# AdaLN block: causal Taylor-feature attention and eight-expert routed feed-forward layer

A Trainium2 kernel in raw Bass, and a series of changes to it. Each change is traced through the code, then its result is given.

Each engine runs its own program, and hand-placed semaphores order all of them. Normalisation, attention and router logits run in units of four 128-token tiles; a threshold search then picks `CAP` = 512 tokens for each of eight experts, so `CT` is 4 column tiles. For each expert gpsimd gathers rows into the ring `xg`, PE transposes them and runs two matmul layers, and the second layer's product goes to PSUM banks 4 and 5. The vector engine adds the bias into `o_b` (counted by `s_ob`), multiplies by probability and gate into a ring of `o_sb` buffers (counted by `s_o`), and gpsimd adds these to `out` by indirect DMA. Every scatter DMA adds 16 to `s_sc`, so one expert adds 64, and `scatter(e)` starts only when all earlier scatters have landed.

## The inputs

The reference program's inputs, by name, type and shape:

~~~text
L0_attn_hidden_states: float32 [16, 256, 128]
L0_attn_Wq: float32 [256, 128]
L0_attn_Wk: float32 [256, 128]
L0_attn_Wv: float32 [128, 128]
L0_attn_Wo: float32 [128, 128]
L0_ffn_Ws: float32 [128, 8]
L0_ffn_bs: float32 [8]
L0_ffn_W1: float32 [8, 128, 512]
L0_ffn_b1: float32 [8, 512]
L0_ffn_W2: float32 [8, 512, 128]
L0_ffn_b2: float32 [8, 128]
L0_c: float32 [16, 128]
L0_wmod: float32 [128, 768]
~~~

## The kernel

This version passes the check below. Parts that the changes do not touch are left out, as marked.

~~~python
import concourse.bass as bass
from concourse import mybir
from contextlib import ExitStack
def adaln_block_kernel(
    nc: bass.Bass,
    x: bass.AP,
    wqk: bass.AP,
    wv: bass.AP,
    wo: bass.AP,
    ws: bass.AP,
    bs: bass.AP,
    w1: bass.AP,
    b1: bass.AP,
    w2: bass.AP,
    b2: bass.AP,
    c: bass.AP,
    wmod: bass.AP,
    out: bass.AP,
):
    fp32 = mybir.dt.float32
    bf16 = mybir.dt.bfloat16
    fp16 = mybir.dt.float16
    i32 = mybir.dt.int32
    u32 = mybir.dt.uint32
    ALU = mybir.AluOpType
    ACT = mybir.ActivationFunctionType
    AX = mybir.AxisListType
    P = 128
    NTOK, D = x.shape
    NB = c.shape[0]
    SEQ = NTOK // NB
    NT = NTOK // P
    HD = 8
    PAIRS = D // HD // 2
    FD = 16
    UT = 4
    UTOK = UT * P
    UNITS = NT // UT
    BK = 64
    NE = ws.shape[1]
    F = w1.shape[2]
    FC = F // P
    CAP = NTOK // NE
    CT = CAP // P
    EPS_LN = 1e-5
    EPS_DEN = 2e-12
    ROW = 2 * D + NE
    NC = 8
    NXG = 5
    NOB = 3
    NACT = 1024
    SHIFTS = [27, 24, 21, 18, 15, 12, 9, 6, 3, 0]
    COL0, COL3, COL1 = 0, 256, 320
    WH = 260
    W2 = 132
    rows = nc.dram_tensor("token_rows", (NTOK, ROW), fp32).ap()
    modrow = nc.dram_tensor("mod_rows", (3, NB * D), fp32).ap()
    ctx = ExitStack()
    with ctx:
        def sb(name, shape, dt):
            return ctx.enter_context(nc.sbuf_tensor(name, shape, dt))
        def sem(name):
            return ctx.enter_context(nc.semaphore(name))
        xall = sb("xall", [P, NT, D], fp32)
        b1_sb = sb("b1_sb", [P, NE, FC], fp32)
        b2_sb = sb("b2_sb", [P, NE, D], fp32)
        bs_sb = sb("bs_sb", [P, NE], fp32)
        ws_sb = sb("ws_sb", [P, NE], fp32)
# ... lines 69 to 89 left out
        HALF = 2 * 16 * UTOK // 2
        q_sb = [[area_f[:, (2 * p + g) * UTOK:(2 * p + g + 1) * UTOK] for g in range(2)] for p in range(2)]
        k_bd = [[area_f[:, 4 * UTOK + (2 * p + g) * 2 * UTOK:4 * UTOK + (2 * p + g + 1) * 2 * UTOK]
                 .rearrange("p (b a k) -> p b a k", b=UTOK // BK, a=2) for g in range(2)] for p in range(2)]
        wmod_sb = area_f[:, HALF:HALF + 6 * D]
        taken = [HALF + 6 * D]
        def small(n):
            at = taken[0]
            taken[0] += n * D
            v = area_f[0:NB, at:at + n * D]
            return v if n == 1 else v.rearrange("b (n d) -> b n d", n=n)
        c_sb, c_exp, c_den, c_sig, c_silu = (small(1) for _ in range(5))
        mod_sb, g_sign, g_mag, modout = small(6), small(2), small(2), small(4)
        iota_i = area_f[:, taken[0]:taken[0] + CT + CAP].bitcast(i32)
        own2 = area_f[:, taken[0] + CT + CAP:taken[0] + CT + CAP + P].rearrange("p (h e c) -> p h e c", h=2, e=NE)
        area_b = area[:, :, :, :].rearrange("p a h t -> p (a h t)")
        p_all = area_f[:, 0:NTOK // 2]
        p_odd = area_f[:, NTOK // 2:NTOK // 2 + NACT]
        pr_rep = area_f[:, NTOK:NTOK + NTOK // 2].rearrange("p (t e c) -> p t e c", t=NT, e=NE)
        hits = area_b[:, 4 * NTOK - NTOK // 2:4 * NTOK]
        signs = area_b[:, 3 * NTOK:3 * NTOK + NACT]
        xg = [area_f[:, HALF + n * CT * ROW:HALF + (n + 1) * CT * ROW].rearrange("p (j r) -> p j r", j=CT)
              for n in range(NXG - 1)]
        xg.append(area_f[:, 0:CT * ROW].rearrange("p (j r) -> p j r", j=CT))
        at = HALF + (NXG - 1) * CT * ROW
        g_sb = area_f[:, at:at + FC * CAP].rearrange("p (k s) -> p k s", k=FC)
        at += FC * CAP
        x_t = [area_f[:, at + n * CAP:at + (n + 1) * CAP] for n in range(2)]
        at += 2 * CAP
        o_b = area_f[:, at:at + CT * D].rearrange("p (j d) -> p j d", j=CT)
        w1_sb = xall[:, :, :].rearrange("p t d -> p (t d)").rearrange("p (e f) -> p e f", e=NE)
        w2_sb = modb[:, 0:2, :, :].rearrange("p a b d -> p (a b d)").rearrange("p (e k d) -> p e k d", e=NE, k=FC)
        v_bd = [sb(f"v_bd{p}", [P, UTOK // BK, PAIRS, 32], fp32) for p in range(2)]
        wgt = [sb(f"wgt{p}", [P, 4, 2, WH], fp32) for p in range(2)]
        wgt2 = [sb(f"wgt2{p}", [P, 4, 2, W2], fp32) for p in range(2)]
        head_i = sb("head_i", [P, 1], i32)
        head_odd = sb("head_odd", [P, 1], i32)
        head_m = sb("head_m", [P, 2], fp32)
        csum = sb("csum", [P, 4], fp32)
        xc1 = sb("xc1", [P, UT, D], fp32)
# ... lines 130 to 169 left out
        blk32 = sb("blk32", [P, P], bf16)
        before32 = sb("before32", [P, P], bf16)
        upto = sb("upto", [P, P], bf16)
        after = sb("after", [P, P], bf16)
        slot = sb("slot", [P, CT], fp32)
        slot_i = sb("slot_i", [P, CAP], mybir.dt.int16)
        pick = sb("pick", [P, 2, 4, 2 * NT + 1], bf16)
        pick_t = sb("pick_t", [P, 4, P], bf16)
        n_tile = sb("n_tile", [P, 4], bf16)
        first = sb("first", [P, 4], fp32)
        begun = sb("begun", [P, 4, CAP], bf16)
        low = sb("low", [P, 2, CT, P], bf16)
        inside = sb("inside", [P, NE, CT], fp32)
        tok_i = sb("tok_i", [P, NE, CT], i32)
        idx = sb("idx", [P, NE, CT], i32)
        o_sb = [sb(f"o_sb{n}", [P, CT, D], fp32) for n in range(NOB)]
        ps = ctx.enter_context(nc.psum_tensor("ps", [P, 8, 512], fp32))
        B_F2, B_PV, B_FR, B_PO = 4, 5, 6, 7
        T_BANK = 0
        SLOT_BANK = [6, 0, 1, 2, 3, 7, 4, 5]
        s_x = sem("x_loaded")
        s_x1t = sem("second_unit_loaded")
        s_wa = sem("projection_weights_loaded")
        s_wb = sem("output_weights_loaded")
        s_wf = sem("ffn_weights_loaded")
        s_c = sem("cond_loaded")
        s_k0 = sem("consts_zeroed")
        s_const = sem("consts_ready")
        s_vz = sem("v_zeroed")
        s_vinit = sem("v_ones_ready")
        s_mod = [sem(f"mod_step{n}") for n in range(13)]
# ... lines 201 to 269 left out
        s_dl = sem("delta_ready")
        s_bs = sem("base_ready")
        s_ts = sem("threshold_selected")
        s_thp = sem("threshold_psum")
        s_pick = sem("picked")
        s_ptk = sem("pick_t_psum")
        s_nt = sem("tile_counts_ready")
        s_pkt = sem("pick_t_ready")
        s_fp = sem("first_psum")
        s_first = sem("first_ready")
        s_beg = sem("begun_ready")
        s_sl = sem("slots_psum")
        s_in = sem("inside_ready")
        s_tok = sem("token_ready")
        s_idx = sem("index_ready")
        s_xg = [sem(f"gathered{n}") for n in range(NXG)]
        s_xtp = sem("x_t_psum")
        s_xt = sem("x_t_ready")
        s_h1 = sem("hidden_psum")
        s_g = sem("gelu_ready")
        s_op = sem("expert_psum")
        s_ob = sem("expert_biased")
        s_o = sem("expert_ready")
        s_sc = sem("scattered")
        NX = 3
        def wait(eng, s, v):
            if isinstance(v, int) and v <= 0:
                return
            eng.wait_ge(s, v)
        def units(eng, unit):
            unit(0, 0, True, False)
            unit(1, 1, False, False)
            with eng.Fori(0, (UNITS - 4) // 2) as it:
                for par in (0, 1):
                    unit(it * 2 + (2 + par), par, False, False)
            unit(UNITS - 2, 0, False, False)
            unit(UNITS - 1, 1, False, True)
        s_turn = sem("turn")
        def alone(eng):
            eng.sem_inc(s_turn, 1)
        block = ctx.enter_context(nc.Block())
        @block.sync
        def _(eng):
            eng.dma_start(c_sb[:, :], c).then_inc(s_c, 16)
            for bb in range(2):
                eng.sem_inc(s_x1o[bb], 16)
                eng.sem_inc(s_h2o[bb], 16)
            xv = x.rearrange("(t p) d -> p t d", p=P)
            eng.dma_start(xall[:, 0:UT, :], xv[:, 0:UT, :]).then_inc(s_x, 16)
            eng.dma_start(wmod_sb, wmod).then_inc(s_mod[10], 16)
            eng.dma_start(wqk_sb[:, :, :], wqk.rearrange("p (g m) -> p g m", g=4)).then_inc(s_wa, 16)
            eng.dma_start(wv_sb[:, :, :], wv.rearrange("p (a m) -> p a m", a=2)).then_inc(s_wa, 16)
            eng.dma_start(xall[:, UT:2 * UT, :], xv[:, UT:2 * UT, :]).then_inc(s_x1t, 16)
            eng.dma_start(wo_sb[:, :], wo).then_inc(s_wb, 16)
            eng.dma_start(ws_sb[:, :], ws).then_inc(s_wb, 16)
            eng.dma_start(bs_sb[:, :], bs.unsqueeze(0).broadcast_to([P, NE])).then_inc(s_wb, 16)
            eng.wait_ge(s_x, 16)
            for n in range(NX - 1):
                t0, t1 = (2 * UT + k * (NT - 2 * UT) // (NX - 1) for k in (n, n + 1))
                eng.dma_start(xall[:, t0:t1, :], xv[:, t0:t1, :]).then_inc(s_x, 16)
            eng.wait_ge(s_mod[9], 1)
            for n in range(3):
                eng.dma_start(modrow[n, :].rearrange("(b d) -> b d", b=NB), modout[:, n, :])\
                   .then_inc(s_modst, 16)
            eng.wait_ge(s_modst, 48)
            for n, t in enumerate((ga_sb, cb_sb, sb_sb)):
                eng.dma_start(t[:, :, :].rearrange("p b d -> p (b d)"),
                              modrow[n, :].unsqueeze(0).broadcast_to([P, NB * D])).then_inc(s_bc, 16)
            def store_x1(v, bb, last=False):
                if last:
                    eng.wait_ge(s_x1l, 1)
                else:
                    eng.wait_ge(s_x1, 2 * v + bb + 2)
                eng.dma_start(out[bass.ds((v * 2 + bb) * SEQ, SEQ), :].rearrange("(t p) d -> p t d", p=P),
                              x1[bb][:, :, :]).then_inc(s_x1o[bb], 16)
            def store_h2(v, bb, last=False):
                if last:
                    eng.wait_ge(s_h2l, 1)
                else:
                    eng.wait_ge(s_h2, 2 * v + bb + 1)
                eng.dma_start(rows[bass.ds((v * 2 + bb) * SEQ, SEQ), 0:D].rearrange("(t p) d -> p t d", p=P),
                              h2[bb][:, :, :]).then_inc(s_h2o[bb], 16)
            def unit(u, par, first, last):
                if not first:
                    for bb in range(2):
                        store_x1(u - 1, bb)
                        store_h2(u - 1, bb)
            units(eng, unit)
            for bb in range(2):
                store_x1(UNITS - 1, bb, bb == 1)
                store_h2(UNITS - 1, bb, bb == 1)
            eng.dma_start(w1_sb, w1.rearrange("e p f -> p e f")).then_inc(s_wf, 16)
            for e in range(NE):
                eng.dma_start(w2_sb[:, e, :, :], w2[e, :, :].rearrange("(k p) d -> p k d", p=P)).then_inc(s_wf, 16)
            eng.wait_ge(s_pte, 1)
            with nc.allow_non_contiguous_dma(reason="eight probabilities a token"):
                eng.dma_start(rows[:, 2 * D:ROW].rearrange("(t p) e -> p t e", p=P), pr_te[:, :, :]).then_inc(s_pro, 16)
        @block.gpsimd
        def _(eng):
            eng.sem_inc(s_x1, 1)
            eng.sem_inc(s_h2c, 1)
            nc.gpsimd.iota(head_i[:, :], pattern=[[0, 1]], base=0, channel_multiplier=1).then_inc(s_hi, 1)
            nc.gpsimd.memset(ident[:, :], 0.0).then_inc(s_k0, 1)
            nc.gpsimd.memset(ones_f[:, :], 1.0)
            nc.gpsimd.memset(mask[:, :, :], 1.0).then_inc(s_k0, 1)
# ... lines 375 to 387 left out
            eng.dma_start(b2_sb[:, :, :].rearrange("p e d -> p (e d)"),
                          b2.rearrange("e d -> (e d)").unsqueeze(0).broadcast_to([P, NE * D])).then_inc(s_bias, 16)
            def routing_constants():
                nc.gpsimd.memset(own2[:, :, :, :], 1.0)
# ... lines 392 to 419 left out
                nc.gpsimd.tensor_tensor(own[:, :].rearrange("p (e c) -> p e c", e=NE), own2[:, 0, :, :], own2[:, 1, :, :],
                                        ALU.add)
                nc.gpsimd.tensor_tensor(fold[:, :], ident[:, 0:P // 2], ident[:, P // 2:P], ALU.add).then_inc(s_ci, 1)
                eng.wait_ge(s_ci, 3)
                nc.gpsimd.tensor_scalar(fold_s[:, :], fold[:, :], -0.5, None, ALU.mult)
                nc.gpsimd.affine_select(out=before32[:, :], in_=blk32[:, :], compare_op=ALU.is_gt, fill=0.0, base=0,
                                        pattern=[[1, P]], channel_multiplier=-1).then_inc(s_cb, 1)
            def rstd(n, s_mo, s_ve, s_rs, mom, vare, rs):
                cols = vare.shape[1]
                eng.wait_ge(s_mo, n + 1)
                alone(eng)
                nc.gpsimd.tensor_scalar(vare, mom[:, :, 1], EPS_LN, None, ALU.add).then_inc(s_ve, 1)
                eng.wait_ge(s_ve, n + 1)
                nc.gpsimd.tensor_tensor(rs, vare, half_neg[:, 0:cols], ALU.pow).then_inc(s_rs, 1)
            def rstd1_of(n, par):
                rstd(n, s_mo1, s_ve1, s_rs1, mom1[par], vare1[:, :], rstd1[par][:, :])
            def rstd2_of(v, bb):
                rstd(2 * v + bb, s_mo2, s_ve2, s_rs2, mom2, vare2[:, :], rstd2[:, :])
            def residual_add(v, bb):
                eng.wait_ge(s_x1o[bb], 16 * v + 16)
                eng.wait_ge(s_ga, 2 * v + bb + 1)
                t0 = v * UT + 2 * bb
                nc.gpsimd.tensor_tensor(x1[bb][:, :, :], gated[:, :, :], xall[:, bass.ds(t0, 2), :], ALU.add)\
                    .then_inc(s_x1, 1)
            def modulate2(v, bb):
# ... lines 445 to 448 left out
                nc.gpsimd.tensor_tensor(h2c[:, :, :], xn2[:, :, :],
                                        cb_sb[:, bass.ds(b, 1), :].broadcast_to([P, 2, D]), ALU.mult).then_inc(s_h2c, 1)
                eng.wait_ge(s_h2c, n + 2)
                nc.gpsimd.tensor_tensor(h2[bb][:, :, :], h2c[:, :, :],
                                        sb_sb[:, bass.ds(b, 1), :].broadcast_to([P, 2, D]), ALU.add).then_inc(s_h2, 1)
            def normalise1(u, par):
                eng.wait_ge(s_rs1, u + 1)
# ... lines 456 to 478 left out
                    residual_add(v, 1)
                    modulate2(v, 0)
                    rstd2_of(v, 1)
                    modulate2(v, 1)
                if not (isinstance(u, int) and u >= UNITS - 2):
                    rstd1_of(u + 2, par)
            units(eng, unit)
            v = UNITS - 1
            residual_add(v, 0)
            rstd2_of(v, 0)
            modulate2(v, 0)
            rstd2_of(v, 1)
            eng.wait_ge(s_gbk, 1)
            eng.dma_start(rows[:, D:2 * D].rearrange("(b n) d -> b n d", b=NB),
                          gb_mod[:, :].unsqueeze(1).broadcast_to([NB, SEQ, D])).then_inc(s_gbrow, 16)
            def gather(e, j0=0, j1=CT):
                if j0 == 0:
                    eng.wait_ge(s_idx, e + 1)
                    if e >= NXG:
                        eng.wait_ge(s_o, CT * (e - NXG + 1))
                for j in range(j0, j1):
                    eng.indirect_dma_start(out=xg[e % NXG][:, j, :], out_offset=None, in_=rows[:, :],
                                           in_offset=bass.IndirectOffsetOnAxis(ap=idx[:, e, j:j + 1].bitcast(u32), axis=0))\
                       .then_inc(s_xg[e % NXG], 16)
            def scatter(e):
                if e:
                    eng.wait_ge(s_sc, 16 * CT * e)
                for j in range(CT):
                    eng.wait_ge(s_o, CT * e + j + 1)
                    eng.indirect_dma_start(out=out[:, :],
                                           out_offset=bass.IndirectOffsetOnAxis(ap=idx[:, e, j:j + 1].bitcast(u32), axis=0),
                                           in_=o_sb[e % NOB][:, j, :], in_offset=None, compute_op=ALU.add)\
                       .then_inc(s_sc, 16)
            for bb in range(2):
                eng.wait_ge(s_x1o[bb], 16 * UNITS + 16)
                eng.wait_ge(s_h2o[bb], 16 * UNITS + 16)
            eng.wait_ge(s_gbrow, 16)
            eng.wait_ge(s_pro, 16)
            for e in range(NXG):
                gather(e)
            scatter(0)
            gather(5, 0, 2)
            scatter(1)
            gather(5, 2, 4)
            scatter(2)
            gather(6, 0, 2)
            scatter(3)
            gather(6, 2, 4)
            scatter(4)
            gather(7, 0, 2)
            scatter(5)
            gather(7, 2, 4)
            scatter(6)
            scatter(7)
            eng.wait_ge(s_sc, 16 * CT * NE)
        @block.scalar
        def _(eng):
            eng.wait_ge(s_c, 16)
            nc.scalar.activation(c_exp[:, :], c_sb[:, :], ACT.Exp, scale=-1.0).then_inc(s_mod[0], 1)
            eng.wait_ge(s_const, 1)
            for p in range(2):
                k = nc.scalar.activation(v_bd[p][:, :, :, :].rearrange("p j r d -> p (j r d)")
                                         .rearrange("p (a b) -> p a b", b=P),
                                         ones_f[:, :].unsqueeze(1).broadcast_to([P, 16, P]), ACT.Copy, scale=0.0)
            k.then_inc(s_vz, 1)
            def q_copy(u, g, par):
                eng.wait_ge(s_qp, 2 * u + g + 1)
                nc.scalar.activation(q_sb[par][g], ps[:, B_FR if g else B_F2, :], ACT.Copy).then_inc(s_q, 1)
            def k_copy(u, par):
                eng.wait_ge(s_kp, 2 * u + 1)
                eng.wait_ge(s_hm, 3)
                src = ps[:, B_FR, :].rearrange("p (b k) -> p b k", k=BK)
                for h in range(2):
                    k = nc.scalar.activation(k_bd[par][0][:, :, h, :], src, ACT.Copy, scale=head_m[:, h:h + 1])
                k.then_inc(s_k[0], 1)
            def modulate1(u):
                eng.wait_ge(s_htp, u + 1)
                for bb in range(2):
                    b = u * 2 + bb
                    k = nc.scalar.activation(h_t[:, bb * SEQ:(bb + 1) * SEQ], ps[:, B_FR, bb * SEQ:(bb + 1) * SEQ],
                                             ACT.Identity, scale=ca_t[:, bass.ds(b, 1)], bias=sa_t[:, bass.ds(b, 1)])
                k.then_inc(s_ht, 1)
            def v_copies(u, par):
                eng.wait_ge(s_vp, u + 1)
                for rows_of, at in ((slice(BK, P), HD + 1), (slice(0, BK), 0)):
                    k = nc.scalar.activation(v_bd[par][rows_of, :, :, at:at + HD].rearrange("p j r d -> p (j r) d"),
                                             ps[rows_of, B_F2, :].rearrange("p (a d) -> p a d", d=HD), ACT.Copy)
                k.then_inc(s_v, 1)
            def square(u, qd, bb, half):
                eng.wait_ge(s_scp, 6 * u + 3 * qd + bb + 2)
                wait(eng, s_pv, 4 * u + 2 * qd + bb - 1)
                k = nc.scalar.activation(wgt[bb][:, 2 * half:2 * half + 2, :, 0:256],
                                         ps[:, 2 * half:2 * half + 2, :].rearrange("p c (a q) -> p c a q", a=2),
                                         ACT.Square, scale=0.25, bias=1.0)
                if half:
                    k.then_inc(s_sq, 1)
            def square2(u, qd):
                eng.wait_ge(s_scp, 6 * u + 3 * qd + 1)
                wait(eng, s_pv, 4 * u + 2 * qd - 2)
                nc.scalar.activation(wgt2[qd][:, :, :, 0:2 * BK],
                                     ps[:, 0:4, 0:4 * BK].rearrange("p c (b q) -> p c b q", b=2),
                                     ACT.Square, scale=0.25, bias=1.0).then_inc(s_sq, 1)
            def h2_copy(v, bb, bank=B_PO):
                eng.wait_ge(s_h2p, 2 * v + bb + 1)
                nc.scalar.activation(h2_t[:, :], ps[:, bank, 0:SEQ], ACT.Copy).then_inc(s_h2t, 1)
# ... lines 584 to 621 left out
            nc.scalar.activation(pr_rep[:, NT // 2:NT, :, :],
                                 pr[:, :, NT // 2:NT].rearrange("p e t -> p t e").unsqueeze(3)
                                 .broadcast_to([P, NT // 2, NE, NC]), ACT.Copy).then_inc(s_rep[1], 1)
            nc.scalar.activation(pr_te[:, :, :].rearrange("p t e -> p e t"), pr[:, :, :], ACT.Copy).then_inc(s_pte, 1)
            for n in range(2, 4):
# ... lines 627 to 646 left out
        def _(eng):
            eng.sem_inc(s_lg, 1)
            eng.wait_ge(s_mod[0], 1)
            nc.vector.tensor_scalar(c_den[:, :], c_exp[:, :], 1.0, None, ALU.add).then_inc(s_mod[1], 1)
            eng.wait_ge(s_mod[1], 1)
            nc.vector.reciprocal(c_sig[:, :], c_den[:, :]).then_inc(s_mod[2], 1)
            eng.wait_ge(s_mod[2], 1)
            nc.vector.tensor_tensor(c_silu[:, :], c_sb[:, :], c_sig[:, :], ALU.mult).then_inc(s_mod[3], 1)
            def moments1(n, par):
                wait(eng, s_mo1, n)
# ... lines 657 to 666 left out
            def k_copy(u, par):
                eng.wait_ge(s_kp, 2 * u + 2)
                eng.wait_ge(s_hm, 3)
                src = ps[:, B_F2, :].rearrange("p (b k) -> p b k", k=BK)
                for h in range(2):
                    k = nc.vector.tensor_scalar(k_bd[par][1][:, :, h, :], src, head_m[:, h:h + 1], None, ALU.mult)
                k.then_inc(s_k[1], 1)
            def mask_first(u, qd, bb):
# ... lines 675 to 680 left out
                d = w[:, :, 0, 0:BK]
                nc.vector.scalar_tensor_tensor(d, d, 1.0, m1, ALU.add, ALU.mult).then_inc(s_mk, 1)
            def mask_2(u, qd):
                eng.wait_ge(s_sq, 6 * u + 3 * qd + 1)
                d = wgt2[qd][:, :, :, 0:BK].rearrange("p c b q -> p (c b) q")
                nc.vector.scalar_tensor_tensor(d, d, 1.0, mask[:, 0:1, :].broadcast_to([P, 8, BK]), ALU.add, ALU.mult)\
                    .then_inc(s_mk, 1)
            def y_out(Q, bb, qd):
                eng.wait_ge(s_pv, Q + 1)
                nc.vector.tensor_scalar(csum[:, 1:4], ps[:, B_PV, SEQ:SEQ + 3], csum[:, 0:1], None, ALU.add).then_inc(s_cs, 1)
                eng.wait_ge(s_cs, Q + 1)
                nc.vector.tensor_tensor(y_t[bb][:, :, qd, :].rearrange("p (i s) k -> p i s k", s=2),
                                        ps[:, B_PV, 0:SEQ].rearrange("p (i s k) -> p i s k", s=2, k=32),
                                        csum[:, :].unsqueeze(2).unsqueeze(3).broadcast_to([P, 4, 2, 32]), ALU.add)\
                    .then_inc(s_yt, 1)
# ... lines 696 to 710 left out
            def gate(v, bb, bank=B_PO):
                eng.wait_ge(s_at, 2 * v + bb + 1)
                eng.wait_ge(s_x1, 2 * v + bb + 1)
                nc.vector.tensor_tensor(gated[:, :, :], ps[:, bank, SEQ:2 * SEQ].rearrange("p (t d) -> p t d", t=2),
                                        ga_sb[:, bass.ds(v * 2 + bb, 1), :].broadcast_to([P, 2, D]), ALU.mult)\
                    .then_inc(s_ga, 1)
# ... lines 717 to 738 left out
            def last_residual(v):
                eng.wait_ge(s_x1o[1], 16 * v + 16)
                eng.wait_ge(s_ga, 2 * v + 2)
                nc.vector.tensor_tensor(x1[1][:, :, :], gated[:, :, :], xall[:, v * UT + 2:v * UT + 4, :], ALU.add)\
                    .then_inc(s_x1l, 1)
# ... lines 744 to 752 left out
            def logits(v, bb, bank=B_PO):
                eng.wait_ge(s_lgp, 2 * v + bb + 1)
                nc.vector.tensor_tensor(lg[:, :, bass.ds(v * UT + 2 * bb, 2)],
                                        ps[:, bank, SEQ:SEQ + 2 * NE].rearrange("p (t e) -> p e t", t=2),
                                        bs_sb[:, :].unsqueeze(2).broadcast_to([P, NE, 2]), ALU.add).then_inc(s_lg, 1)
            eng.wait_ge(s_hi, 1)
            nc.vector.tensor_scalar(head_odd[:, :], head_i[:, :], FD, None, ALU.bitwise_and).then_inc(s_hm, 1)
            eng.wait_ge(s_hm, 1)
            nc.vector.tensor_scalar(head_m[:, 1:2], head_odd[:, :], 1.0 / FD, None, ALU.mult).then_inc(s_hm, 1)
            eng.wait_ge(s_hm, 2)
            nc.vector.tensor_scalar(head_m[:, 0:1], head_m[:, 1:2], -1.0, 1.0, ALU.mult, ALU.add).then_inc(s_hm, 1)
            nc.vector.tensor_scalar(row_i[:, :], head_i[:, :], 31, None, ALU.bitwise_and).then_inc(s_hm, 1)
            eng.wait_ge(s_hm, 4)
            nc.vector.tensor_scalar(eps_at[:, 0:1], row_i[:, :], HD, EPS_DEN, ALU.is_equal, ALU.mult)
            nc.vector.tensor_scalar(eps_at[:, 1:2], row_i[:, :], 2 * HD + 1, EPS_DEN, ALU.is_equal, ALU.mult).then_inc(s_hm, 1)
            eng.wait_ge(s_hm, 5)
            nc.vector.tensor_tensor(csum[:, 0:1], eps_at[:, 0:1], eps_at[:, 1:2], ALU.add).then_inc(s_hm, 1)
            eng.wait_ge(s_mod[4], 1)
            nc.vector.tensor_copy(c_t[:, :], ps[:, 0, 0:NB]).then_inc(s_mod[5], 1)
# ... lines 772 to 786 left out
            def mod_rows():
# ... lines 788 to 793 left out
                nc.vector.tensor_scalar(g_sign[:, :, :], g, 0.0, 2.0, ALU.is_ge, ALU.mult)
                nc.vector.scalar_tensor_tensor(g_mag[:, :, :], g, -1.0, g, ALU.mult, ALU.max).then_inc(s_mod[8], 1)
                eng.wait_ge(s_mod[8], 1)
                nc.vector.tensor_scalar(g_mag[:, :, :], g_mag[:, :, :], 0.25, None, ALU.max).then_inc(s_mod[8], 1)
                eng.wait_ge(s_mod[8], 2)
                nc.vector.scalar_tensor_tensor(modout[:, 0:4:3, :], g_sign[:, :, :], 1.0, g_mag[:, :, :],
# ... lines 800 to 864 left out
            def link(ins):
                done[0] += 1
                ins.then_inc(s_r, 1)
                eng.wait_ge(s_r, done[0])
# ... lines 869 to 875 left out
            nc.vector.tensor_tensor(pr[:, :, :], ex[:, :, :], rsm[:, :].unsqueeze(1).broadcast_to([P, NE, NT]),
                                    ALU.mult).then_inc(s_pr, 1)
            eng.wait_ge(s_bs, 1)
            nc.vector.memset(base[:, 0:1], 0)
            nc.vector.tensor_copy(base[:, 1:2], digits[:, 0:1]).then_inc(s_bs, 1)
            eng.wait_ge(s_pr, 1)
            nc.vector.tensor_copy(pr_rep[:, 0:NT // 2, :, :],
                                  pr[:, :, 0:NT // 2].rearrange("p e t -> p t e").unsqueeze(3)
                                  .broadcast_to([P, NT // 2, NE, NC])).then_inc(s_rep[0], 1)
            for n in range(2):
                eng.wait_ge(s_ptp, n + 1)
# ... lines 887 to 889 left out
            for n, shift in enumerate(SHIFTS):
# ... lines 891 to 899 left out
                if summed:
                    nc.vector.tensor_scalar(next_base[:, 0:1], base[:, 0:1], -2.0 ** shift, None, ALU.add)
                    nc.vector.scalar_tensor_tensor(next_base[:, 1:2], base[:, 0:1], -2.0 ** shift,
                                                   digits[:, n + 1:n + 2], ALU.add, ALU.add).then_inc(s_nb, 1)
                elif not last:
                    nc.vector.tensor_copy(next_base[:, 0:1], base[:, 0:1])
                    nc.vector.tensor_tensor(next_base[:, 1:2], base[:, 0:1], digits[:, n + 1:n + 2], ALU.bitwise_or)
                eng.wait_ge(s_tot, n + 1)
                nc.vector.scalar_tensor_tensor(reached[:, :], ps[:, 4, 0:NE * NC], float(CAP if last else CAP - NACT),
                                               own[:, :], ALU.is_ge, ALU.mult, accum_out=steps_up[:, :])                    .then_inc(s_rch, 1)
                eng.wait_ge(s_rch, n + 1)
                if summed:
                    eng.wait_ge(s_nb, n + 1)
                    nc.vector.scalar_tensor_tensor(base[:, :], steps_up[:, :].broadcast_to([P, 2]), 2.0 ** shift,
                                                   next_base[:, :], ALU.mult, ALU.add).then_inc(s_bs, 1)
                    continue
                nc.vector.tensor_scalar(delta[:, :], steps_up[:, :], -1.0, 2.0 ** shift, ALU.add, ALU.mult)\
# ... lines 917 to 942 left out
            def count_inside(e):
                eng.wait_ge(s_sl, e // 4 + 1)
                for j in range(CT):
                    k = nc.vector.tensor_scalar(low[:, e % 2, j, 0:P - 1], ps[:, SLOT_BANK[e], j * P:(j + 1) * P - 1],
                                                slot[:, j:j + 1], -float(P), ALU.is_le, ALU.add,
                                                accum_out=inside[:, e, j:j + 1])
                k.then_inc(s_in, 1)
            count_inside(0)
            for e in range(NE):
                eng.wait_ge(s_in, e + 1)
                nc.vector.scalar_tensor_tensor(tok_i[:, e, :], ps[:, SLOT_BANK[e], P - 1:512:P], float(P),
                                               inside[:, e, :], ALU.mult, ALU.add).then_inc(s_tok, 1)
                if 0 < e < NE - 1:
                    count_inside(e + 1)
                eng.wait_ge(s_tok, e + 1)
                nc.vector.tensor_scalar(idx[:, e, :], tok_i[:, e, :], NTOK - 1, None, ALU.bitwise_and).then_inc(s_idx, 1)
                if e == 0:
                    count_inside(1)
            def x_copy(e):
                eng.wait_ge(s_xtp, e + 1)
                nc.vector.tensor_copy(x_t[e % 2], ps[:, 6 + e % 2, :]).then_inc(s_xt, 1)
            eng.wait_ge(s_bias, 32)
            x_copy(0)
            for e in range(NE):
                if e + 1 < NXG + 1:
                    x_copy(e + 1)
                if e >= NOB:
                    eng.wait_ge(s_sc, 16 * CT * (e - NOB + 1))
                g = xg[e % NXG]
                for j in range(CT):
                    n = CT * e + j
                    eng.wait_ge(s_op, n + 1)
                    if e:
                        eng.wait_ge(s_o, n - CT + 1)
                    nc.vector.tensor_tensor(o_b[:, j, :], ps[:, 4 + j % 2, j * P:(j + 1) * P], b2_sb[:, e, :], ALU.add)\
                        .then_inc(s_ob, 1)
                    eng.wait_ge(s_ob, n + 1)
                    nc.vector.scalar_tensor_tensor(o_sb[e % NOB][:, j, :], o_b[:, j, :],
                                                   g[:, j, 2 * D + e:2 * D + e + 1], g[:, j, D:2 * D],
                                                   ALU.mult, ALU.mult).then_inc(s_o, 1)
                if NXG <= e < NE - 1:
                    x_copy(e + 1)
        @block.tensor
        def _(eng):
            mm = nc.tensor.matmul
            tr = nc.tensor.transpose
            def to_h_t(u):
                eng.wait_ge(s_xn1, u + 1)
                wait(eng, s_q, 2 * u)
                for t in range(UT):
                    k = tr(ps[:, B_FR, t * P:(t + 1) * P], xn1[:, t, :], ident[:, :])
                k.then_inc(s_htp, 1)
            def project_q(u, g):
                eng.wait_ge(s_ht, u + 1)
                if g:
                    eng.wait_ge(s_k[0], u + 1)
                else:
                    wait(eng, s_k[1], u)
                mm(ps[:, B_FR if g else B_F2, :], wqk_sb[:, 2 * g, :], h_t[:, :], start=True, stop=True)\
                    .then_inc(s_qp, 1)
            def project_k(u, g):
                eng.wait_ge(s_ht, u + 1)
                if g:
                    eng.wait_ge(s_v, u + 1)
                mm(ps[:, B_F2 if g else B_FR, :], wqk_sb[:, 2 * g + 1, :], h_t[:, :], start=True, stop=True)\
                    .then_inc(s_kp, 1)
            def project_v(u):
                eng.wait_ge(s_q, 2 * u + 1)
                for j in range(UTOK // BK):
                    for hh in range(2):
                        k = mm(ps[BK * hh:BK * hh + BK, B_F2, j * BK:(j + 1) * BK], h_t[:, j * BK:(j + 1) * BK],
                               wv_sb[:, hh, :], start=True, stop=True)
                k.then_inc(s_vp, 1)
            def score(par, qd, bb, key, cc, col):
                t0 = bb * SEQ
                r = slice(2 * FD * cc, 2 * FD * cc + 2 * FD)
                return mm(ps[:, cc, col:col + SEQ - key * BK],
                          k_bd[par][qd][r, 4 * bb + key, :, :].rearrange("p a k -> p (a k)"),
                          q_sb[par][qd][r, t0 + key * BK:t0 + SEQ], start=True, stop=True)
            def scores(u, par, qd, bb):
                wait(eng, s_sq, 6 * u + 3 * qd + bb + 1)
                for key, col in ((0, COL0), (1, COL1), (3, COL3)):
                    for cc in range(4):
                        k = score(par, qd, bb, key, cc, col)
                k.then_inc(s_scp, 1)
# ... lines 1028 to 1069 left out
            def route(v, bb, bank=B_PO):
                eng.wait_ge(s_h2t, 2 * v + bb + 1)
                for t in range(2):
                    k = mm(ps[:, bank, SEQ + t * NE:SEQ + (t + 1) * NE], h2_t[:, t * P:(t + 1) * P], ws_sb[:, :],
                           start=True, stop=True)
                k.then_inc(s_lgp, 1)
            eng.wait_ge(s_const, 1)
            eng.wait_ge(s_mod[3], 1)
            tr(ps[:, 0, 0:NB], c_silu[:, :], ident[0:NB, 0:NB]).then_inc(s_mod[4], 1)
            eng.wait_ge(s_mod[5], 1)
            eng.wait_ge(s_mod[10], 16)
            mm(ps[:, 0, NB:2 * NB], wmod_sb[:, D:2 * D], c_t[:, :], start=True, stop=True)
            mm(ps[:, 0, 2 * NB:3 * NB], wmod_sb[:, 0:D], c_t[:, :], start=True, stop=True).then_inc(s_mod[6], 1)
            eng.wait_ge(s_wa, 32)
            to_h_t(0)
# ... lines 1085 to 1088 left out
            def unit(u, par, first, last):
# ... lines 1090 to 1094 left out
                if first:
                    mm(ps[0:NB, B_PO, :], c_t[:, :], wmod_sb[:, 0:512], start=True, stop=True)
                    mm(ps[0:NB, B_PV, 0:256], c_t[:, :], wmod_sb[:, 512:768], start=True, stop=True).then_inc(s_mod[12], 1)
                if later:
                    to_h2_t(v - 1, 1)
# ... lines 1100 to 1151 left out
            for n in range(len(SHIFTS)):
# ... lines 1153 to 1156 left out
                eng.wait_ge(s_cnt, n + 1)
                mm(ps[:, 4, 0:NE * NC], cnt[:, 0:1].broadcast_to([P, P]), fold[:, :], start=last, stop=True)                    .then_inc(s_tot, 1)
            eng.wait_ge(s_ts, 1)
            mm(ps[:, 4, 64:64 + NE], ones_f[:, :], thr_sel[:, :], start=True, stop=True).then_inc(s_thp, 1)
            eng.wait_ge(s_pick, 1)
            for h in range(2):
                for a in range(2):
                    for q in range(4):
                        at = ps[32 * q:32 * q + 32, 2, (2 * a + h) * P:(2 * a + h + 1) * P]
                        mm(at, pick[:, h, q, 1 + 32 * a:33 + 32 * a], upto[:, :], start=True, stop=False)
                        k = mm(at, pick[:, h, q, 32 * a:32 + 32 * a], after[:, :], start=False, stop=True)
            k.then_inc(s_ptk, 1)
            eng.wait_ge(s_nt, 1)
            mm(ps[:, 3, 0:4], before32[:, :], n_tile[:, :], start=True, stop=False, skip_group_check=True)
            mm(ps[:, 3, 2:4], blk32[:, :], n_tile[:, 0:2], start=False, stop=True, skip_group_check=True).then_inc(s_fp, 1)
            eng.wait_ge(s_pkt, 1)
            for h in range(2):
                eng.wait_ge(s_beg, h + 1)
                for j in range(CT):
                    for a in range(2):
                        for q in range(4):
                            g = 2 * a + h
                            k = mm(ps[:, SLOT_BANK[4 * h + q], j * P:(j + 1) * P],
                                   begun[32 * q:32 * q + 32, g, j * P:(j + 1) * P],
                                   pick_t[32 * q:32 * q + 32, g, :], start=(a == 0), stop=(a == 1))
                k.then_inc(s_sl, 1)
            eng.wait_ge(s_wf, 16 * (1 + NE))
            def to_x_t(e):
                eng.wait_ge(s_xg[e % NXG], 16 * CT * (e // NXG + 1))
                if e == 1:
                    eng.wait_ge(s_idx, 6)
                if e >= 2:
                    eng.wait_ge(s_xt, e - 1)
                for j in range(CT):
                    k = tr(ps[:, 6 + e % 2, j * P:(j + 1) * P], xg[e % NXG][:, j, 0:D], ident[:, :])
                k.then_inc(s_xtp, 1)
            to_x_t(0)
            for e in range(NE):
                eng.wait_ge(s_xt, e + 1)
                for k in range(FC):
                    if e:
                        eng.wait_ge(s_g, FC * (e - 1) + k + 1)
                    else:
                        eng.wait_ge(s_idx, k + 2)
                    mm(ps[:, k, :], w1_sb[:, e, k * P:(k + 1) * P], x_t[e % 2], start=True, stop=True).then_inc(s_h1, 1)
                if e + 1 < NXG + 1:
                    to_x_t(e + 1)
                eng.wait_ge(s_g, FC * e + FC)
                if e < 2:
                    eng.wait_ge(s_idx, 7 + e)
                for j in range(CT):
                    if CT * e + j >= 2:
                        eng.wait_ge(s_ob, CT * e + j - 1)
                    for k in range(FC):
                        last = mm(ps[:, 4 + j % 2, j * P:(j + 1) * P], g_sb[:, k, j * P:(j + 1) * P], w2_sb[:, e, k, :],
                                  start=(k == 0), stop=(k == FC - 1))
                    last.then_inc(s_op, 1)
                if NXG <= e < NE - 1:
                    to_x_t(e + 1)
def kernel(L0_attn_hidden_states, L0_attn_Wq, L0_attn_Wk, L0_attn_Wv, L0_attn_Wo, L0_ffn_Ws, L0_ffn_bs, L0_ffn_W1,
           L0_ffn_b1, L0_ffn_W2, L0_ffn_b2, L0_c, L0_wmod):
    import numpy as np
    import concourse.bacc as bacc
    from concourse import mybir as _mybir
    from concourse.bass_utils import run_bass_kernel_spmd
    a = np.asarray
    nb, seq, d = L0_attn_hidden_states.shape
    heads, fd, hd, p = 16, 16, 8, 128
    feat = lambda w: a(w).reshape(2, 1, p, d).transpose(3, 0, 1, 2)
    wqk = np.concatenate([feat(L0_attn_Wq), feat(L0_attn_Wk)], axis=2).reshape(d, 4 * p)
    wv = a(L0_attn_Wv).reshape(heads // 2, 2, hd, d).transpose(3, 1, 0, 2).reshape(d, d)
    wo = a(L0_attn_Wo).T.reshape(2, 4, 2 * hd, d).transpose(1, 0, 2, 3).reshape(d, d)
    ne, _, f = L0_ffn_W1.shape
    b1 = a(L0_ffn_b1).reshape(ne, f // p, p).transpose(2, 0, 1).reshape(p, ne * (f // p))
    ins = {
        "x": a(L0_attn_hidden_states).reshape(nb * seq, d), "wqk": wqk, "wv": wv, "wo": wo,
        "ws": a(L0_ffn_Ws), "bs": a(L0_ffn_bs), "w1": a(L0_ffn_W1), "b1": b1, "w2": a(L0_ffn_W2), "b2": a(L0_ffn_b2),
        "c": a(L0_c), "wmod": a(L0_wmod),
    }
    nc = bacc.Bacc("TRN2", target_bir_lowering=False, num_devices=1)
    arrays, args = {}, []
    for name, v in ins.items():
        v = np.ascontiguousarray(v)
        arrays[f"in_{name}"] = v
        args.append(nc.dram_tensor(f"in_{name}", v.shape, _mybir.dt.from_np(v.dtype), kind="ExternalInput").ap())
    args.append(nc.dram_tensor("out_y", (nb * seq, d), _mybir.dt.float32, kind="ExternalOutput").ap())
    adaln_block_kernel(nc, *args)
    r = run_bass_kernel_spmd(nc, [arrays], core_ids=[0])
    return r.results[0]["out_y"].reshape(nb, seq, d)
~~~

## The check

Each version is built for the chip and then run in the instruction-level simulator with its race detector on. The run must end, and the outputs must be finite and agree with the reference within bounds. A version can fail by a data race (a PSUM bank conflict among them), a semaphore race, a deadlock, NaN or inf, wrong values, a read of memory that it has not written, or a refusal by the build. The simulator fills memory that was never written with NaN and refuses most reads of bytes that still belong to an earlier tile.

## Change 1, to the kernel above

~~~diff
--- before.py
+++ after.py
@@ -47,7 +47,6 @@
     ROW = 2 * D + NE
     NC = 8
     NXG = 5
-    NOB = 3
     NACT = 1024
     SHIFTS = [27, 24, 21, 18, 15, 12, 9, 6, 3, 0]
     COL0, COL3, COL1 = 0, 256, 320
@@ -182,7 +181,7 @@
         inside = sb("inside", [P, NE, CT], fp32)
         tok_i = sb("tok_i", [P, NE, CT], i32)
         idx = sb("idx", [P, NE, CT], i32)
-        o_sb = [sb(f"o_sb{n}", [P, CT, D], fp32) for n in range(NOB)]
+        o_sb = [sb(f"o_sb{n}", [P, CT, D], fp32) for n in range(2)]
         ps = ctx.enter_context(nc.psum_tensor("ps", [P, 8, 512], fp32))
         B_F2, B_PV, B_FR, B_PO = 4, 5, 6, 7
         T_BANK = 0
@@ -495,19 +494,19 @@
                 if j0 == 0:
                     eng.wait_ge(s_idx, e + 1)
                     if e >= NXG:
-                        eng.wait_ge(s_o, CT * (e - NXG + 1))
+                        eng.wait_ge(s_o, e - NXG + 1)
                 for j in range(j0, j1):
                     eng.indirect_dma_start(out=xg[e % NXG][:, j, :], out_offset=None, in_=rows[:, :],
                                            in_offset=bass.IndirectOffsetOnAxis(ap=idx[:, e, j:j + 1].bitcast(u32), axis=0))\
                        .then_inc(s_xg[e % NXG], 16)
             def scatter(e):
+                eng.wait_ge(s_o, e + 1)
                 if e:
                     eng.wait_ge(s_sc, 16 * CT * e)
                 for j in range(CT):
-                    eng.wait_ge(s_o, CT * e + j + 1)
                     eng.indirect_dma_start(out=out[:, :],
                                            out_offset=bass.IndirectOffsetOnAxis(ap=idx[:, e, j:j + 1].bitcast(u32), axis=0),
-                                           in_=o_sb[e % NOB][:, j, :], in_offset=None, compute_op=ALU.add)\
+                                           in_=o_sb[e % 2][:, j, :], in_offset=None, compute_op=ALU.add)\
                        .then_inc(s_sc, 16)
             for bb in range(2):
                 eng.wait_ge(s_x1o[bb], 16 * UNITS + 16)
@@ -966,20 +965,20 @@
             for e in range(NE):
                 if e + 1 < NXG + 1:
                     x_copy(e + 1)
-                if e >= NOB:
-                    eng.wait_ge(s_sc, 16 * CT * (e - NOB + 1))
+                eng.wait_ge(s_op, e + 1)
+                if e:
+                    eng.wait_ge(s_o, e)
+                nc.vector.tensor_tensor(o_b[:, :, :], ps[:, 4 + e % 2, :].rearrange("p (j d) -> p j d", j=CT),
+                                        b2_sb[:, e:e + 1, :].broadcast_to([P, CT, D]), ALU.add).then_inc(s_ob, 1)
+                eng.wait_ge(s_ob, e + 1)
+                if e >= 2:
+                    eng.wait_ge(s_sc, 16 * CT * (e - 1))
                 g = xg[e % NXG]
                 for j in range(CT):
-                    n = CT * e + j
-                    eng.wait_ge(s_op, n + 1)
-                    if e:
-                        eng.wait_ge(s_o, n - CT + 1)
-                    nc.vector.tensor_tensor(o_b[:, j, :], ps[:, 4 + j % 2, j * P:(j + 1) * P], b2_sb[:, e, :], ALU.add)\
-                        .then_inc(s_ob, 1)
-                    eng.wait_ge(s_ob, n + 1)
-                    nc.vector.scalar_tensor_tensor(o_sb[e % NOB][:, j, :], o_b[:, j, :],
-                                                   g[:, j, 2 * D + e:2 * D + e + 1], g[:, j, D:2 * D],
-                                                   ALU.mult, ALU.mult).then_inc(s_o, 1)
+                    k = nc.vector.scalar_tensor_tensor(o_sb[e % 2][:, j, :], o_b[:, j, :],
+                                                       g[:, j, 2 * D + e:2 * D + e + 1], g[:, j, D:2 * D],
+                                                       ALU.mult, ALU.mult)
+                k.then_inc(s_o, 1)
                 if NXG <= e < NE - 1:
                     x_copy(e + 1)
         @block.tensor
@@ -1204,13 +1203,13 @@
                 eng.wait_ge(s_g, FC * e + FC)
                 if e < 2:
                     eng.wait_ge(s_idx, 7 + e)
+                if e >= 2:
+                    eng.wait_ge(s_ob, e - 1)
                 for j in range(CT):
-                    if CT * e + j >= 2:
-                        eng.wait_ge(s_ob, CT * e + j - 1)
                     for k in range(FC):
-                        last = mm(ps[:, 4 + j % 2, j * P:(j + 1) * P], g_sb[:, k, j * P:(j + 1) * P], w2_sb[:, e, k, :],
+                        last = mm(ps[:, 4 + e % 2, j * P:(j + 1) * P], g_sb[:, k, j * P:(j + 1) * P], w2_sb[:, e, k, :],
                                   start=(k == 0), stop=(k == FC - 1))
-                    last.then_inc(s_op, 1)
+                last.then_inc(s_op, 1)
                 if NXG <= e < NE - 1:
                     to_x_t(e + 1)
 def kernel(L0_attn_hidden_states, L0_attn_Wq, L0_attn_Wk, L0_attn_Wv, L0_attn_Wo, L0_ffn_Ws, L0_ffn_bs, L0_ffn_W1,
~~~

The expert output stage now signals once per expert instead of once per column tile, puts each expert in PSUM bank `4 + e % 2`, and keeps two `o_sb` buffers. Two things are to be checked: whether every wait on `s_op`, `s_ob` and `s_o` counts in experts, and whether each bank and each `o_sb` buffer is rewritten only after its last reader has finished.

On PE, `last.then_inc(s_op, 1)` stands after the `j` loop, one increment for sixteen matmuls. The Trainium skill's page "TensorE: Matmul & The Clock Gate" states that matmuls complete in program order, so `s_op >= e + 1` covers all of expert `e`. One bias add per expert raises `s_ob`, awaited as `e + 1` by the vector engine and `e - 1` by PE. `s_o` rises on the fourth product of the strictly in-order vector queue; its waits are `e + 1` in `scatter`, `e` before `o_b` is overwritten, and 1, 2, 3 in `gather` for experts 5, 6, 7. All printed waits count experts.

Bank `4 + e % 2` was last read by expert `e - 2`'s add, increment number `e - 1` of `s_ob`, exactly PE's wait. Meanwhile expert `e - 1` is read from the other bank. `o_sb[e % 2]` was last read by `scatter(e - 2)`, which ends at 64·(`e` − 1), the awaited `s_sc`. `scatter(e - 1)` cannot add to it sooner. Reaching it needs no `s_o` above `e - 1`, raised by earlier experts.

Verdict: it passes the check.

Result: the version passed the check.

## Change 2, to the kernel above

~~~diff
--- before.py
+++ after.py
@@ -966,8 +966,8 @@
             for e in range(NE):
                 if e + 1 < NXG + 1:
                     x_copy(e + 1)
-                if e >= NOB:
-                    eng.wait_ge(s_sc, 16 * CT * (e - NOB + 1))
+                if e >= 2:
+                    eng.wait_ge(s_sc, 16 * CT * (e - 1))
                 g = xg[e % NXG]
                 for j in range(CT):
                     n = CT * e + j
~~~

The vector engine now waits, from the third expert on, for the scatter of expert `e - 2`, while `o_sb` keeps `NOB` buffers. Two things are to be checked: whether the new count on `s_sc` covers the last scatter that reads `o_sb[e % NOB]`, and whether that count can be reached without any step that itself waits for expert `e`.

Expert `e` writes `o_sb[e % NOB]` with `NOB = 3`, and `scatter(e)` reads the same expression. The previous user of that buffer is expert `e - 3`, whose four scatter DMAs bring `s_sc` to 64·(`e` − 2). The new wait is `16 * CT * (e - 1)`, which is 64·(`e` − 1): 128 at expert 3, where 64 would cover `scatter(0)`, and 384 at expert 7, where 320 would cover `scatter(4)`. `scatter(e)` starts only after `eng.wait_ge(s_sc, 16 * CT * e)`, so the counts cannot be filled by later scatters. The last reader has landed before each write.

The count 64·(`e` − 1) is reached when `scatter(e - 2)` lands, and that scatter waits for `s_o` up to 4·(`e` − 1). The vector engine raised those increments in earlier iterations. The gathers queued ahead of it ask for no more: `gather(5, 0, 2)` wants `s_o >= 4` ahead of `scatter(1)`, `gather(6, 0, 2)` wants 8 ahead of `scatter(3)`, and `gather(7, 0, 2)` wants 12 ahead of `scatter(5)`. Nothing in that chain waits for expert `e`, so no circle closes.

Verdict: it passes the check.

Result: the version passed the check.

## Change 3, to the kernel above

~~~diff
--- before.py
+++ after.py
@@ -1204,11 +1204,11 @@
                 eng.wait_ge(s_g, FC * e + FC)
                 if e < 2:
                     eng.wait_ge(s_idx, 7 + e)
+                if e >= 2:
+                    eng.wait_ge(s_ob, CT * (e - 1))
                 for j in range(CT):
-                    if CT * e + j >= 2:
-                        eng.wait_ge(s_ob, CT * e + j - 1)
                     for k in range(FC):
-                        last = mm(ps[:, 4 + j % 2, j * P:(j + 1) * P], g_sb[:, k, j * P:(j + 1) * P], w2_sb[:, e, k, :],
+                        last = mm(ps[:, 4 + e % 2, j * P:(j + 1) * P], g_sb[:, k, j * P:(j + 1) * P], w2_sb[:, e, k, :],
                                   start=(k == 0), stop=(k == FC - 1))
                     last.then_inc(s_op, 1)
                 if NXG <= e < NE - 1:
~~~

The second-layer matmuls now write bank `4 + e % 2` rather than `4 + j % 2`, and wait on `s_ob` once per expert. Two things are to be checked: whether the wait for `CT * (e - 1)` covers every earlier read of the bank being written, and whether the vector engine's bias add reads, for each `j`, the bank that holds that expert's product.

The line `eng.wait_ge(s_ob, CT * (e - 1))` applies from expert 2 on, where it asks for 4, the adds of expert 0. The vector engine still reads `ps[:, 4 + j % 2, j * P:(j + 1) * P]`, so expert 1's adds for `j` = 0 and 2 also read bank 4 and are not covered. Expert 0 meets trouble earlier, with no `s_ob` wait at all.

For expert 0 all four products go to bank 4, and `last.then_inc(s_op, 1)` sits inside the `j` loop. The group for `j` = 0 raises `s_op` to 1, `eng.wait_ge(s_op, n + 1)` lets the vector engine go, and the add reads columns 0 to 127 of bank 4. PE meanwhile writes `j` = 1, 2, 3 into columns 128 to 511 of that bank, waiting for nothing. Disjoint columns do not help: the Trainium skill's page "PSUM — Partial Sum Buffer" says two engines on one bank and quadrant collide and the hardware does not arbitrate.

The add for `j` = 1 would then read bank 5, which holds slot sums (`SLOT_BANK[7]` is 5), but `j` = 0 comes first in the vector queue.

Verdict: it fails with a data race.

Result: the version failed with a data race.

~~~text
PsumBankConflict: PSUM bank conflict (core 0): DVE READ(ps) and the earlier PE WRITE(ps) both use PSUM bank 4, partitions 0-31, and nothing orders them: the earlier instruction is PE instruction #1477 and engine DVE is only synchronized with PE instructions through #1467. Two engines may not access one 2048-byte PSUM bank within the same 32-partition quadrant at the same time, reads included and whether or not their bytes overlap (here partitions 0-127 on PE and 0-127 on DVE): the bank is one single-ported RAM per partition and the hardware does not arbitrate. On trn2 the NEFF runs to completion and NRT reports TRAINIUM_NC_ERROR_TYPE_PSUM_COLLISION (NRT_EXEC_COMPLETED_WITH_ERR, code 1004), a colliding read can return corrupted data and a colliding Activation or DVE write is mostly dropped; measured for every pairing of a PE write, an Activation read or write and a DVE read or write in one block, clean across quadrants and across banks. Order the two with a semaphore wait, or put them on different banks. (neuron-cc's scheduler fences such pairs, in a pass concourse does not run; Tile serializes the accesses to each PSUM bank.)
[cut]
~~~

## Change 4, on top of change 1

~~~diff
--- before.py
+++ after.py
@@ -46,7 +46,6 @@
     EPS_DEN = 2e-12
     ROW = 2 * D + NE
     NC = 8
-    NXG = 5
     NACT = 1024
     SHIFTS = [27, 24, 21, 18, 15, 12, 9, 6, 3, 0]
     COL0, COL3, COL1 = 0, 256, 320
@@ -108,9 +107,8 @@
         hits = area_b[:, 4 * NTOK - NTOK // 2:4 * NTOK]
         signs = area_b[:, 3 * NTOK:3 * NTOK + NACT]
         xg = [area_f[:, HALF + n * CT * ROW:HALF + (n + 1) * CT * ROW].rearrange("p (j r) -> p j r", j=CT)
-              for n in range(NXG - 1)]
-        xg.append(area_f[:, 0:CT * ROW].rearrange("p (j r) -> p j r", j=CT))
-        at = HALF + (NXG - 1) * CT * ROW
+              for n in range(4)]
+        at = HALF + 4 * CT * ROW
         g_sb = area_f[:, at:at + FC * CAP].rearrange("p (k s) -> p k s", k=FC)
         at += FC * CAP
         x_t = [area_f[:, at + n * CAP:at + (n + 1) * CAP] for n in range(2)]
@@ -281,7 +279,7 @@
         s_in = sem("inside_ready")
         s_tok = sem("token_ready")
         s_idx = sem("index_ready")
-        s_xg = [sem(f"gathered{n}") for n in range(NXG)]
+        s_xg = [sem(f"gathered{n}") for n in range(4)]
         s_xtp = sem("x_t_psum")
         s_xt = sem("x_t_ready")
         s_h1 = sem("hidden_psum")
@@ -306,7 +304,7 @@
         s_turn = sem("turn")
         def alone(eng):
             eng.sem_inc(s_turn, 1)
-        block = ctx.enter_context(nc.Block())
+        block = ctx.enter_context(nc.Block(no_gpsimd_drain=True))
         @block.sync
         def _(eng):
             eng.dma_start(c_sb[:, :], c).then_inc(s_c, 16)
@@ -490,15 +488,14 @@
             eng.wait_ge(s_gbk, 1)
             eng.dma_start(rows[:, D:2 * D].rearrange("(b n) d -> b n d", b=NB),
                           gb_mod[:, :].unsqueeze(1).broadcast_to([NB, SEQ, D])).then_inc(s_gbrow, 16)
-            def gather(e, j0=0, j1=CT):
-                if j0 == 0:
-                    eng.wait_ge(s_idx, e + 1)
-                    if e >= NXG:
-                        eng.wait_ge(s_o, e - NXG + 1)
-                for j in range(j0, j1):
-                    eng.indirect_dma_start(out=xg[e % NXG][:, j, :], out_offset=None, in_=rows[:, :],
+            def gather(e):
+                eng.wait_ge(s_idx, e + 1)
+                if e >= 4:
+                    eng.wait_ge(s_o, e - 3)
+                for j in range(CT):
+                    eng.indirect_dma_start(out=xg[e % 4][:, j, :], out_offset=None, in_=rows[:, :],
                                            in_offset=bass.IndirectOffsetOnAxis(ap=idx[:, e, j:j + 1].bitcast(u32), axis=0))\
-                       .then_inc(s_xg[e % NXG], 16)
+                       .then_inc(s_xg[e % 4], 16)
             def scatter(e):
                 eng.wait_ge(s_o, e + 1)
                 if e:
@@ -513,22 +510,12 @@
                 eng.wait_ge(s_h2o[bb], 16 * UNITS + 16)
             eng.wait_ge(s_gbrow, 16)
             eng.wait_ge(s_pro, 16)
-            for e in range(NXG):
+            for e in range(3):
                 gather(e)
-            scatter(0)
-            gather(5, 0, 2)
-            scatter(1)
-            gather(5, 2, 4)
-            scatter(2)
-            gather(6, 0, 2)
-            scatter(3)
-            gather(6, 2, 4)
-            scatter(4)
-            gather(7, 0, 2)
-            scatter(5)
-            gather(7, 2, 4)
-            scatter(6)
-            scatter(7)
+            for e in range(NE):
+                if e + 3 < NE:
+                    gather(e + 3)
+                scatter(e)
             eng.wait_ge(s_sc, 16 * CT * NE)
         @block.scalar
         def _(eng):
@@ -963,7 +950,7 @@
             eng.wait_ge(s_bias, 32)
             x_copy(0)
             for e in range(NE):
-                if e + 1 < NXG + 1:
+                if e + 1 < NE:
                     x_copy(e + 1)
                 eng.wait_ge(s_op, e + 1)
                 if e:
@@ -973,14 +960,12 @@
                 eng.wait_ge(s_ob, e + 1)
                 if e >= 2:
                     eng.wait_ge(s_sc, 16 * CT * (e - 1))
-                g = xg[e % NXG]
+                g = xg[e % 4]
                 for j in range(CT):
                     k = nc.vector.scalar_tensor_tensor(o_sb[e % 2][:, j, :], o_b[:, j, :],
                                                        g[:, j, 2 * D + e:2 * D + e + 1], g[:, j, D:2 * D],
                                                        ALU.mult, ALU.mult)
                 k.then_inc(s_o, 1)
-                if NXG <= e < NE - 1:
-                    x_copy(e + 1)
         @block.tensor
         def _(eng):
             mm = nc.tensor.matmul
@@ -1181,13 +1166,13 @@
                 k.then_inc(s_sl, 1)
             eng.wait_ge(s_wf, 16 * (1 + NE))
             def to_x_t(e):
-                eng.wait_ge(s_xg[e % NXG], 16 * CT * (e // NXG + 1))
+                eng.wait_ge(s_xg[e % 4], 16 * CT * (e // 4 + 1))
                 if e == 1:
                     eng.wait_ge(s_idx, 6)
                 if e >= 2:
                     eng.wait_ge(s_xt, e - 1)
                 for j in range(CT):
-                    k = tr(ps[:, 6 + e % 2, j * P:(j + 1) * P], xg[e % NXG][:, j, 0:D], ident[:, :])
+                    k = tr(ps[:, 6 + e % 2, j * P:(j + 1) * P], xg[e % 4][:, j, 0:D], ident[:, :])
                 k.then_inc(s_xtp, 1)
             to_x_t(0)
             for e in range(NE):
@@ -1198,7 +1183,7 @@
                     else:
                         eng.wait_ge(s_idx, k + 2)
                     mm(ps[:, k, :], w1_sb[:, e, k * P:(k + 1) * P], x_t[e % 2], start=True, stop=True).then_inc(s_h1, 1)
-                if e + 1 < NXG + 1:
+                if e + 1 < NE:
                     to_x_t(e + 1)
                 eng.wait_ge(s_g, FC * e + FC)
                 if e < 2:
@@ -1210,8 +1195,6 @@
                         last = mm(ps[:, 4 + e % 2, j * P:(j + 1) * P], g_sb[:, k, j * P:(j + 1) * P], w2_sb[:, e, k, :],
                                   start=(k == 0), stop=(k == FC - 1))
                 last.then_inc(s_op, 1)
-                if NXG <= e < NE - 1:
-                    to_x_t(e + 1)
 def kernel(L0_attn_hidden_states, L0_attn_Wq, L0_attn_Wk, L0_attn_Wv, L0_attn_Wo, L0_ffn_Ws, L0_ffn_bs, L0_ffn_W1,
            L0_ffn_b1, L0_ffn_W2, L0_ffn_b2, L0_c, L0_wmod):
     import numpy as np
~~~

The gather ring shrinks from five `xg` buffers to four, gathers run three experts ahead in a uniform loop, and the block gets `no_gpsimd_drain=True`. Two things are to be checked: whether the `s_o` wait in `gather` protects the last readers of `xg[e % 4]` and can be met before `scatter(e - 3)`, and whether all gpsimd DMAs have completed when the block ends.

`gather(e)` refills `xg[e % 4]`, last used by expert `e - 4`, after `eng.wait_ge(s_o, e - 3)`. That count is raised by expert `e - 4`'s last product, which reads `g`. The product waited for `s_op` from second-layer matmuls that follow the transposes of that buffer on PE, so both readers are done. In the loop, `gather(e)` follows `scatter(e - 4)`, whose own wait is `s_o >= e - 3`; the gather's wait is then already met and precedes `scatter(e - 3)` harmlessly. Expert `e` needs `gather(e + 1)` for `x_copy(e + 1)`; that gather and the scatters queued ahead of it ask for no `s_o` above `e - 2`. The first four slots keep their addresses, and `to_x_t` waits 64 for experts 0 to 3 and 128 for 4 to 7.

At the end gpsimd runs `eng.wait_ge(s_sc, 16 * CT * NE)`, 512, which equals 32 scatters of 16. The Trainium skill's page "DMA: Bandwidth & Descriptors" says the full count means the data landed. Every gather is awaited by `to_x_t`, the gate rows by `s_gbrow` and the bias load by `s_bias`. No printed gpsimd DMA is still open when the block ends.

Verdict: it passes the check.

Result: the version passed the check.
